# A change to a kernel

A Trainium2 kernel in raw Bass. Each change is traced through the code before it is run; then its result is given, and at the end why.

## The inputs

From the reference program:

~~~python
kernel_name = 'mk_decoder_preln_d1_seqx_r4_a8ff14'
~~~

The reference program's inputs, by name, type and shape:

~~~text
x: float32 [8, 512, 256]
ctx_1024: float32 [8, 512, 256]
L0_attn_Wqkv: float32 [256, 768]
L0_attn_bqkv: float32 [768]
L0_attn_Wln: float32 [256, 256]
L0_attn_bln: float32 [256]
L0_xattn_Wq: float32 [1024, 256]
L0_xattn_bq: float32 [1024]
L0_xattn_Wk: float32 [1024, 256]
L0_xattn_bk: float32 [1024]
L0_xattn_Wv: float32 [1024, 256]
L0_xattn_bv: float32 [1024]
L0_xattn_Wo: float32 [256, 1024]
L0_xattn_bo: float32 [256]
L0_ffn_router_w: float32 [256, 16]
L0_ffn_router_b: float32 [16]
L0_ffn_w1: float32 [16, 256, 512]
L0_ffn_b1: float32 [16, 512]
L0_ffn_w2: float32 [16, 512, 256]
L0_ffn_b2: float32 [16, 256]
~~~

## The kernel

This version passes the check below. Parts that the changes do not touch are left out, as marked.

~~~python
from contextlib import ExitStack
import numpy as np
import concourse.bass as bass
from concourse import mybir
F32 = mybir.dt.float32
F32R = mybir.dt.float32r
BF16 = mybir.dt.bfloat16
I32 = mybir.dt.int32
ACT = mybir.ActivationFunctionType
ALU = mybir.AluOpType
AX = mybir.AxisListType
P = 128
B, S, D = 8, 512, 256
# ... lines 14 to 17 left out
PAIRS = H // 2
E, TOPK, FF = 16, 4, 512
FC = FF // P
TOKENS = B * S
ALL_TILES = TOKENS // P
ROWS = 256
RT = ROWS // P
REGION = TOKENS + ROWS
MOE_TILES = (TOKENS * TOPK + E * (ROWS - 1)) // ROWS
WE = KC * FF
# ... lines 28 to 33 stand in the diff
    def __init__(self, nc, stack, name, events, step=1):
        self.sem = stack.enter_context(nc.semaphore(name))
        self.order = list(events)
        self.value = {event: (i + 1) * step for i, event in enumerate(self.order)}
        self.given = 0
    def of(self, event):
        assert self.order[self.given] == event, (self.sem, self.order[self.given], event)
        self.given += 1
        return self.sem
class Waits:
    def __init__(self, engine):
        self.engine, self.passed = engine, {}
    def wait_ge(self, signal, event, when=True):
        if when and self.passed.get(id(signal), 0) < signal.value[event]:
            self.engine.wait_ge(signal.sem, signal.value[event])
            self.passed[id(signal)] = signal.value[event]
class Phase:
    def __init__(self, nc, stack, sems, name):
        self.nc, self.stack, self.sems, self.name = nc, stack, sems, name
    def sb(self, name, shape, dtype=F32):
        return self.stack.enter_context(self.nc.sbuf_tensor(f"{self.name}_{name}", shape, dtype))
    def bank(self, name):
        return self.stack.enter_context(self.nc.psum_tensor(f"{self.name}_{name}", [P, 512], F32))
    def counts(self, name, events):
        return Signal(self.nc, self.sems, f"{self.name}_{name}", events)
    def landed(self, name, events):
        return Signal(self.nc, self.sems, f"{self.name}_{name}", events, 16)
# ... lines 61 to 67 left out
def over_tiles(row, tiles):
    return row.rearrange("p (a c) -> p a c", a=1).broadcast_to([P, tiles, row.shape[1]])
def over_columns(ap, n):
    return ap.rearrange("p (t a) -> p t a", a=1).broadcast_to([P, ap.shape[1], n])
def first_attention(nc, sems, d, x1_dram, W):
    with ExitStack() as stack:
        p = Phase(nc, stack, sems, "a1")
        sb, signal, landed = p.sb, p.counts, p.landed
# ... lines 76 to 82 left out
        rstd, power = sb("ln_rstd", [P, N_TILES]), sb("ln_power", [P, N_TILES])
# ... lines 84 to 110 left out
        tiles = [(b, t) for b in batches for t in range(N_TILES)]
        blocks = [(b, c) for b in batches for c in range(KC)]
        const = signal("const", ["zero", "ident"])
        ones_set = signal("ones_set", ["power", "ones", "half"])
        stage_in, stage_hi = landed("stage_in", ["wqkv", "wln"]), signal("stage_hi", ["wqkv", "wln"])
        stage_lo = signal("stage_lo", ["wqkv", "wln"])
        bias_in = landed("bias_in", ["bqkv", "bvT", "bln"])
        x_loaded = [landed(f"x_loaded{i}", batches[i::2]) for i in range(2)]
# ... lines 119 to 121 left out
        qk_pe, qk_ev = signal("qk_pe", tiles), signal("qk_ev", tiles)
        v_pe, v_ev, v_hi, v_lo = (signal(n, halves) for n in ("v_pe", "v_ev", "v_hi", "v_lo"))
        qk_st, qk_ag, qk_nm, s2_var, s2_inv = (signal(n, halves) for n in ("qk_st", "qk_ag", "qk_nm", "s2_var", "s2_inv"))
        squared = signal("squared", [(b, t, part) for b, t in tiles for part in ("q", "q4", "k")])
# ... lines 126 to 149 left out
        def sync(sp):
            w = Waits(sp)
            for step, at in plan:
                if step == "find_mean":
# ... lines 154 to 156 left out
                    sp.dma_start(x_in[b % 2][:], d['x'][b].rearrange("(t p) c -> p t c", p=P)
                                 ).then_inc(x_loaded[b % 2].of(b), 16)
# ... lines 159 to 342 left out
        def vector(dve):
# ... lines 344 to 348 left out
            for step, at in plan:
                if step == "find_mean":
                    b = at
                    x = x_in[b % 2]
                    w.wait_ge(x_loaded[b % 2], b)
# ... lines 354 to 362 left out
                    dve.tensor_scalar(rstd[:], mv[:, :, 1], LN_EPS, None, ALU.add).then_inc(x_var.of(b), 1)
# ... lines 364 to 383 left out
                elif step == "project":
# ... lines 385 to 387 left out
                    for t in (2 * u, 2 * u + 1):
# ... lines 389 to 391 left out
                        if t % 2 == 1:
                            w.wait_ge(v_pe, (b, u))
                            w.wait_ge(v_lo, (b - 1, 1), b >= 1)
                            dve.tensor_tensor(v32[:, t - 1:t + 1, :], V[:].rearrange("p (a c) -> p a c", a=2),
                                              over_tiles(bqkv[:, 512:768], 2), op=ALU.add).then_inc(v_ev.of((b, u)), 1)
# ... lines 397 to 401 left out
                elif step == "spread":
# ... lines 403 to 412 left out
                    dve.tensor_scalar(neg_mean[:, js], qk_mv[:, js, 0], -1.0, None, ALU.mult).then_inc(qk_nm.of((b, u)), 1)
# ... lines 414 to 419 left out
                elif step == "scale":
# ... lines 421 to 431 left out
                    dve.tensor_tensor(s4[:, ts], s4[:, ts], aq, op=ALU.mult).then_inc(s4_a.of((b, u)), 1)
# ... lines 433 to 439 left out
                    dve.tensor_tensor(qf[:, ts], s4[:, ts], aq, op=ALU.mult).then_inc(qf_ev.of((b, u)), 1)
# ... lines 441 to 449 left out
                elif step == "state":
# ... lines 451 to 467 left out
                    for c in range(KC):
                        i = dve.tensor_scalar(kv32[:, c, :], KV[:, c * D:(c + 1) * D], knorm[:, c:c + 1], None, ALU.mult)
# ... lines 470 to 472 left out
                elif step == "chunk":
                    name, _ = chunks[at]
                    if name == "WqT":
                        w.wait_ge(chunk_loaded, at)
                        dve.tensor_scalar(chunk_in, chunk_in, HD ** -0.5, None, ALU.mult
                                          ).then_inc(chunk_scaled.of(at), 1)
                elif step == "attend":
                    b = at
                    w.wait_ge(y_pe, (b - 1, 1), b >= 1)
                    for m_ in range(KC):
                        w.wait_ge(yT_hi, (b, m_))
                        dve.scalar_tensor_tensor(yT[1][:, m_, :], QK[m_][:], bvT[:, m_:m_ + 1], f32(yT[0][:, m_, :]),
                                                 op0=ALU.add, op1=sub).then_inc(yT_lo.of((b, m_)), 1)
                elif step == "output":
# ... lines 487 to 489 left out
                    for u, bank in enumerate((Y, V)):
                        ts = slice(2 * u, 2 * u + 2)
                        w.wait_ge(y_pe, (b, u))
                        dve.tensor_tensor(x1[b % 2][:, ts, :], bank[:].rearrange("p (a c) -> p a c", a=2),
                                          xb[b % 3][:, ts, :], op=ALU.add).then_inc(y_ev.of((b, u)), 1)
        def gpsimd(pool):
# ... lines 496 to 498 left out
            pool.affine_select(out=ident[:], in_=ident[:], compare_op=ALU.not_equal, fill=1.0, base=0,
                               pattern=[[-1, P]], channel_multiplier=1).then_inc(const.of("ident"), 1)
            pool.memset(power[:], -0.5).then_inc(ones_set.of("power"), 1)
            pool.memset(ones[:], 1.0).then_inc(ones_set.of("ones"), 1)
            pool.memset(half[:], 0.5).then_inc(ones_set.of("half"), 1)
            for step, at in plan:
                if step == "find_mean":
# ... lines 506 to 508 left out
                    pool.tensor_tensor(rstd[:], rstd[:], power[:], op=ALU.pow).then_inc(x_rstd.of(b), 1)
                elif step == "residual":
                    b = at
                    w.wait_ge(x_loaded[b % 2], b)
                    w.wait_ge(bias_in, "bln")
                    w.wait_ge(y_ev, (b - 3, 1), b >= 3)
                    pool.tensor_tensor(xb[b % 3][:], x_in[b % 2][:], over_tiles(bln[:], N_TILES), op=ALU.add
# ... lines 516 to 528 left out
                elif step == "scale":
# ... lines 530 to 533 left out
                    pool.tensor_tensor(k4[:, ts, :], k2[:, ts, :], k2[:, ts, :], op=ALU.mult).then_inc(k4_ev.of((b, u)), 1)
# ... lines 535 to 549 left out
SCORE_AT = {3: 0, 2: 512, 0: 896, 1: 1024}
# ... lines 551 to 558 left out
BANK_TILES = ((0,), (1, 3), (2,))
ROUTE = ("logits", "top", "shift")
CHOOSE = ("sum", "inv", "prob", "top8", "guard", "marked", "mask", "mask16", "kept", "kept_sum", "kept_inv", "weight",
# ... lines 562 to 568 stand in the diff
    plan += [("transpose_x", (0, 0)), ("transpose_x", (0, 1)), ("project_q", 0)]
    for hh in range(B * H + 2):
        b, h = divmod(hh, H)
        first, second = [], []
        if hh < B * H:
# ... lines 574 to 592 left out
            for i, place in enumerate((1, 4, 7, 10, 13)):
                for later, step in enumerate(("fetch_w2", "split_w2", "store_w2")):
# ... lines 595 to 613 left out
    return plan + [("load_w2", 1), ("output", (b, 0)), ("output", (b, 1)), ("find3", b), ("norm3", b),
                   ("transpose_x3", (b, 0)), ("transpose_x3", (b, 1)), ("route", b), ("choose", b), ("place", b),
                   ("tables", None), ("turn_gates", b), ("add_b2", (b, 0)), ("add_b2", (b, 1))]
def cross_attention(nc, sems, spent, d, x1_dram, out, rows_dram, w2_dram, routing, W, projecting, hold):
    with ExitStack() as stack:
        p = Phase(nc, stack, sems, "xa")
        sb, signal, landed = p.sb, p.counts, p.landed
# ... lines 621 to 629 left out
        rw, rb = sb("rw", [P, KC, E]), sb("rb", [P, E])
        identb, maskb = sb("identb", [P, P], BF16), sb("maskb", [P, P], BF16)
        tri, onesb = sb("tri", [P, P], BF16), sb("onesb", [P, P], BF16)
# ... lines 633 to 638 stand in the diff
                          (("stats", [P, N_TILES, 6]), ("mv", [P, N_TILES, 2]), ("rstd", [P, N_TILES]))) for n in (2, 3)}
        x1 = [cols(f"x1_{i}") for i in range(2)]
        xT = [tuple(upper(f"xT{i}{j}", [P, KC, S]) for j in range(2)) for i in range(2)]
# ... lines 642 to 652 left out
        pads = x1[0][:].rearrange("p t c -> p (t c)")[:, 0:RT * PAY].rearrange("p (a c) -> p a c", c=PAY)
        w2_raw, w2_split = sb("w2_raw", [P, FF]), sb("w2_split", [P, 2, FF], F32R)
        parts2 = list(range(2 * E))
        gates, gatesT = sb("gates", [P, N_TILES, P], F32R), sb("gatesT", [P, S], F32R)
        b2, b2_hi, b2s = xn3[:, 0, 0:D], gatesT[:, 0:D], sb("b2s", [P, D], F32R)
        rows_i = [sb(f"rows{i}", [P, N_TILES, TOPK], I32) for i in range(2)]
# ... lines 659 to 666 left out
        W2 = [hold("w2_hi")]
        heads.close()
# ... lines 669 to 675 stand in the diff
        batches, every = list(range(B)), list(range(B * H))
        blocks = [(b, c) for b in batches for c in range(KC)]
        pairs = list(range(B * PAIRS))
        parts = [(n, j) for n in pairs for j in range(2)]
# ... lines 680 to 686 stand in the diff
        b2_in, b2_ready = landed("b2_in", range(len(GATE_AT))), signal("b2_ready", ["cast", "hi", "lo"])
        x1_in = [landed(f"x1_in{i}", batches[i::2]) for i in range(2)]
        ctx_in, c_hi = landed("ctx_in", batches), signal("c_hi", batches)
# ... lines 690 to 695 left out
        stacked = [landed(f"stacked{i}", [(n, j) for n, j in parts if n % 2 == i]) for i in range(2)]
# ... lines 697 to 705 left out
        x2_out = landed("x2_out", batches)
        id_set = signal("id_set", batches)
        w2_in, w2_out = landed("w2_in", parts2), landed("w2_out", parts2)
# ... lines 709 to 711 left out
        r_dve = signal("r_dve", [(b, n) for b in batches for n in ROUTE + CHOOSE + PLACE] + list(TABLES))
        r_act, r_rows = signal("r_act", batches), signal("r_rows", batches)
        scattered = landed("scattered", [(b, t, k) for b in batches for t in range(N_TILES) for k in range(TOPK)])
        padded = landed("padded", range(E))
        last_scatter = (N_TILES - 1, TOPK - 1)
        bank_of, turn = {}, 0
        freed_by = []
        for step, at in plan:
# ... lines 720 to 726 stand in the diff
                turn += 1
        def bank(step, at):
            return work[bank_of[step, at] % 3]
        def sync(sp):
            w = Waits(sp)
            for step, at in plan:
# ... lines 733 to 770 left out
                elif step == "tables":
                    w.wait_ge(r_dve, "pad")
                    w.wait_ge(pad_set, "id")
                    for e_ in range(E):
                        row = sp.value_load(pad_i[0:1, e_:e_ + 1], min_val=0, max_val=E * REGION - ROWS)
                        sp.dma_start(rows_dram[bass.ds(row, ROWS), :].rearrange("(p a) c -> p a c", p=P), pads
# ... lines 777 to 780 left out
        def tensor(pe):
# ... lines 782 to 788 left out
            for step, at in plan:
                if step == "transpose_x":
                    b, c = at
                    w.wait_ge(ln[2]["norm"], b)
                    PJ = work_bank(step, at)
                    for t in range(N_TILES):
                        m = pe.transpose(PJ[:, t * P:(t + 1) * P], xn[:, t, c * P:(c + 1) * P], ident[:])
                    m.then_inc(x_pe.of(at), 1)
                elif step in ("project_k", "project_q"):
# ... lines 798 to 807 left out
                    PJ = work_bank(step, at)
                    for c in range(KC):
                        for i, (ww, xx) in enumerate(split3(weights, src)):
                            m = pe.matmul(PJ[:], ww[:, c, pr * P:(pr + 1) * P], xx[:, c, :],
                                          start=(c == 0 and i == 0), stop=(c == KC - 1 and i == 2))
                    m.then_inc(projected.of(n), 1)
                elif step == "project_v":
# ... lines 815 to 818 left out
                    PJ = work_bank(step, at)
# ... lines 820 to 840 left out
                elif step == "transpose_probs":
                    hh = at
                    w.wait_ge(s_norm, hh)
                    PJ = work_bank(step, at)
                    for k, target in enumerate((TB[0], TB[1], PJ)):
# ... lines 846 to 864 left out
                elif step == "output":
# ... lines 866 to 868 left out
                    PJ = work_bank(step, at)
                    for t in (2 * u, 2 * u + 1):
                        for pr in range(PAIRS):
                            m = pe.matmul(PJ[:, (t % 2) * D:(t % 2 + 1) * D], oT[:, pr, t * P:(t + 1) * P], WoT[:, pr, :],
                                          start=(pr == 0), stop=(pr == PAIRS - 1))
                    m.then_inc(out_pe.of(at), 1)
                elif step == "transpose_x3":
                    b, c = at
                    w.wait_ge(ln[3]["norm"], b)
                    PJ = work_bank(step, at)
                    for t in range(N_TILES):
                        m = pe.transpose(PJ[:, t * P:(t + 1) * P], xn3[:, t, c * P:(c + 1) * P], ident[:])
                    m.then_inc(x3_pe.of(at), 1)
                elif step == "route":
                    b = at
                    w.wait_ge(x3_ev, (b, KC - 1))
                    PJ = work_bank(step, at)
                    for t in range(N_TILES):
                        for c in range(KC):
                            m = pe.matmul(PJ[:, t * E:(t + 1) * E], xn3T[:, c, t * P:(t + 1) * P], rw[:, c, :],
                                          start=(c == 0), stop=(c == KC - 1))
                    m.then_inc(lg_pe.of(b), 1)
                elif step == "place":
                    b = at
                    w.wait_ge(r_dve, (b, "mask16"))
                    PJ = work_bank(step, at)
                    for t in range(N_TILES + 1):
                        terms = [(tri, t)] if t < N_TILES else []
                        terms += [(onesb, s_) for s_ in range(min(t, N_TILES))]
                        for i, (ww, s_) in enumerate(terms):
                            m = pe.matmul(PJ[:, t * E:(t + 1) * E], ww[:], maskb16[:, s_, :], start=(i == 0),
                                          stop=(i == len(terms) - 1))
                    m.then_inc(pos_pe.of(b), 1)
                elif step == "turn_gates":
                    b = at
                    w.wait_ge(r_dve, (b, "gate_lo"))
                    PJ = work_bank(step, at)
                    for t in range(N_TILES):
                        m = pe.transpose(PJ[:, t * P:(t + 1) * P], f32(gates[:, t, :]), ident[:])
                    m.then_inc(gates_pe.of(b), 1)
                elif step == "add_b2":
# ... lines 910 to 912 left out
                    PJ = work_bank(step, at)
                    for t in (2 * u, 2 * u + 1):
                        m = pe.matmul(PJ[:, (t % 2) * D:(t % 2 + 1) * D], gatesT[:, t * P:(t + 1) * P], b2s[:],
                                      start=True, stop=True)
                    m.then_inc(b2_pe.of(at), 1)
# ... lines 918 to 924 stand in the diff
            w = Waits(act)
            act.dma_start(WoT[:], d['WoT'].rearrange("(k p) n -> p k n", p=P)).then_inc(bias_in.of("WoT"), 16)
# ... lines 927 to 935 left out
            w.wait_ge(const_p, "b2")
            for i, at in enumerate(GATE_AT):
                act.dma_start(b2[at:at + E], d['b2']).then_inc(b2_in.of(i), 16)
            for step, at in plan:
# ... lines 940 to 949 left out
                elif step in ("project_k", "project_q"):
                    n = at
                    PJ, pr = bank(step, at), n % PAIRS
# ... lines 953 to 955 left out
                    for j in range(2):
                        mine = slice(HD * j, HD * j + HD)
                        if step == "project_k":
                            act.activation(ks[n % 2][j][mine, 0, :], PJ[mine, :], ACT.Identity, bias=bkT[mine, pr:pr + 1]
                                           ).then_inc(k_hi.of((n, j)), 1)
                        else:
                            act.activation(qs[n % 2][j][mine, :], PJ[mine, :], ACT.Identity, bias=bqT[mine, pr:pr + 1]
# ... lines 963 to 996 left out
                elif step == "choose":
                    b = at
                    w.wait_ge(r_dve, (b, "shift"))
                    w.wait_ge(const_p, "count")
# ... lines 1001 to 1011 left out
        def vector(dve):
            w = Waits(dve)
            def stats_of(n, b, x):
# ... lines 1015 to 1024 left out
                dve.tensor_scalar(rstd[:], mv[:, :, 1], LN_EPS, None, ALU.add).then_inc(ln[n]["var"].of(b), 1)
# ... lines 1026 to 1032 left out
            for step, at in plan:
# ... lines 1034 to 1037 left out
                elif step == "find2":
# ... lines 1039 to 1041 left out
                    if b == 0:
                        w.wait_ge(bias_in, "rb")
                        dve.tensor_scalar(bqT[:], bqT[:], HD ** -0.5, None, ALU.mult).then_inc(bias_ready.of("bqT"), 1)
                        lo_rows = slice(GATE_AT[2], P)
                        w.wait_ge(b2_in, len(GATE_AT) - 1)
                        dve.tensor_copy(b2_hi, b2).then_inc(b2_ready.of("cast"), 1)
                        w.wait_ge(b2_ready, "cast")
                        dve.tensor_copy(b2s[0:GATE_AT[2], :], b2[0:GATE_AT[2]]).then_inc(b2_ready.of("hi"), 1)
# ... lines 1050 to 1062 left out
                elif step in ("project_k", "project_q"):
                    n = at
                    PJ, pr = bank(step, at), n % PAIRS
# ... lines 1066 to 1090 left out
                elif step == "normalise":
# ... lines 1092 to 1095 left out
                    for i in range(N_TILES):
                        row = prob[hh % 2][:, SCORE_AT[i]:SCORE_AT[i] + (i + 1) * P]
# ... lines 1098 to 1105 left out
                elif step == "output":
# ... lines 1107 to 1112 left out
                    dve.tensor_tensor(x2[:, ts, :], bank(step, at)[:].rearrange("p (a c) -> p a c", a=2),
                                      x1[b % 2][:, ts, :], op=ALU.add).then_inc(x2_ev.of(at), 1)
# ... lines 1115 to 1122 left out
                elif step == "route":
# ... lines 1124 to 1126 left out
                    dve.tensor_tensor(lg[:], bank(step, at)[:, 0:N_TILES * E].rearrange("p (t e) -> p t e", t=N_TILES),
                                      over_tiles(rb[:], N_TILES), op=ALU.add).then_inc(r_dve.of((b, "logits")), 1)
# ... lines 1129 to 1133 left out
                elif step == "choose":
# ... lines 1135 to 1138 left out
                    dve.tensor_reduce(red[:], pr, AX.X, ALU.add).then_inc(r_dve.of((b, "sum")), 1)
# ... lines 1140 to 1142 left out
                    dve.tensor_tensor(pr, pr, over_columns(red[:], E), op=ALU.mult).then_inc(r_dve.of((b, "prob")), 1)
# ... lines 1144 to 1158 left out
                    dve.tensor_tensor(pr, pr, mask[:], op=ALU.mult).then_inc(r_dve.of((b, "kept")), 1)
                    w.wait_ge(r_dve, (b, "kept"))
                    dve.tensor_reduce(red[:], pr, AX.X, ALU.add).then_inc(r_dve.of((b, "kept_sum")), 1)
# ... lines 1162 to 1164 left out
                    dve.tensor_tensor(gate, pr, over_columns(red[:], E), op=ALU.mult).then_inc(r_dve.of((b, "weight")), 1)
                    w.wait_ge(r_dve, (b, "weight"))
                    w.wait_ge(const_p, "gates")
                    w.wait_ge(gates_pe, b - 1, b >= 1)
                    hi, lo, again = (gates[:, :, at_:at_ + E] for at_ in GATE_AT)
# ... lines 1170 to 1177 left out
                elif step == "add_b2":
# ... lines 1179 to 1182 left out
                    dve.tensor_tensor(x2[:, ts, :], bank(step, at)[:].rearrange("p (a c) -> p a c", a=2), x2[:, ts, :],
                                      op=ALU.add).then_inc(b2_ev.of(at), 1)
                elif step == "place":
                    b = at
                    PJ = bank(step, at)
                    w.wait_ge(pos_pe, b)
                    w.wait_ge(const_p, "count")
                    w.wait_ge(r_dve, (b - 1, "count"), b >= 1)
                    dve.tensor_tensor(pos[:], PJ[:, 0:N_TILES * E].rearrange("p (t e) -> p t e", t=N_TILES),
                                      over_tiles(count[:], N_TILES), op=ALU.add).then_inc(r_dve.of((b, "pos")), 1)
                    w.wait_ge(r_dve, (b, "pos"))
                    dve.tensor_tensor(count[:], PJ[:, N_TILES * E:(N_TILES + 1) * E], count[:], op=ALU.add
                                      ).then_inc(r_dve.of((b, "count")), 1)
                    dve.tensor_tensor(key[:], pos[:], over_tiles(ebase[:], N_TILES), op=ALU.add
                                      ).then_inc(r_dve.of((b, "key")), 1)
                    w.wait_ge(r_dve, (b, "key"))
                    dve.tensor_tensor(key[:], key[:], mask[:], op=ALU.mult).then_inc(r_dve.of((b, "key_masked")), 1)
# ... lines 1200 to 1203 left out
                    w.wait_ge(r_dve, (b, "key8"))
                    w.wait_ge(scattered, (b - 2, *last_scatter), b >= 2)
# ... lines 1206 to 1212 stand in the diff
                    dve.memset(one, 1.0).then_inc(r_dve.of("one"), 1)
                    dve.tensor_scalar(scr_i[:], count[:], float(ROWS - 1), None, ALU.add).then_inc(r_dve.of("tiles_up"), 1)
# ... lines 1215 to 1218 left out
                    dve.tensor_copy(tiles, scr_i[:]).then_inc(r_dve.of("tiles"), 1)
                    w.wait_ge(r_dve, "tiles")
                    dve.tensor_tensor_scan(cum, one, tiles, 0.0, ALU.mult, ALU.add).then_inc(r_dve.of("cum"), 1)
                    w.wait_ge(r_dve, "cum")
                    dve.tensor_scalar(hit, cum, number[:, 0:1], None, ALU.is_le).then_inc(r_dve.of("hit"), 1)
                    w.wait_ge(r_dve, "hit")
                    dve.tensor_reduce(owner, hit, AX.X, ALU.add).then_inc(r_dve.of("owner"), 1)
                    w.wait_ge(r_dve, "owner")
                    dve.tensor_tensor(hit, hit, tiles, op=ALU.mult).then_inc(r_dve.of("hit_tiles"), 1)
                    w.wait_ge(r_dve, "hit_tiles")
                    dve.tensor_reduce(before, hit, AX.X, ALU.add).then_inc(r_dve.of("before"), 1)
                    dve.tensor_scalar(some, owner, float(E), None, ALU.is_lt).then_inc(r_dve.of("some"), 1)
                    w.wait_ge(r_dve, "some")
# ... lines 1232 to 1237 stand in the diff
                                             ).then_inc(r_dve.of("row_at"), 1)
                    w.wait_ge(r_dve, "row_at")
                    dve.tensor_tensor(row, row, count[:, 0:1], op=ALU.subtract).then_inc(r_dve.of("row_past"), 1)
                    w.wait_ge(r_dve, "row_past")
                    dve.scalar_tensor_tensor(row, row, some, count[:, 0:1], op0=ALU.mult, op1=ALU.add
                                             ).then_inc(r_dve.of("row_some"), 1)
                    PJ = bank(step, at)
# ... lines 1245 to 1250 stand in the diff
            w.wait_ge(const, "zero")
            pool.affine_select(out=ident[:], in_=ident[:], compare_op=ALU.not_equal, fill=1.0, base=0,
                               pattern=[[-1, P]], channel_multiplier=1).then_inc(const.of("ident"), 1)
# ... lines 1254 to 1257 left out
            pool.affine_select(out=identb[:], in_=identb[:], compare_op=ALU.not_equal, fill=1.0, base=0,
                               pattern=[[-1, P]], channel_multiplier=1).then_inc(mask_set.of("identb"), 1)
            pool.affine_select(out=maskb[:], in_=maskb[:], compare_op=ALU.is_ge, fill=NEG, base=0,
                               pattern=[[-1, P]], channel_multiplier=1).then_inc(mask_set.of("maskb"), 1)
            pool.affine_select(out=tri[:], in_=tri[:], compare_op=ALU.is_ge, fill=0.0, base=-1,
                               pattern=[[1, P]], channel_multiplier=-1).then_inc(mask_set.of("tri"), 1)
            for e_ in range(E):
                i = pool.memset(ebase[:, e_:e_ + 1], float(e_ * REGION + 1))
            i.then_inc(const_p.of("ebase"), 1)
            pool.iota(number[:], [[0, 1]], base=0, channel_multiplier=1, allow_small_or_imprecise_dtypes=True
                      ).then_inc(const_p.of("number"), 1)
            pool.iota(region[:], [[REGION, E]], base=0, channel_multiplier=0, allow_small_or_imprecise_dtypes=True
                      ).then_inc(const_p.of("region"), 1)
            for i_ in range(4):
                pool.memset(probs[:, :, E + i_:E + i_ + 1], float(-1 - i_))
                i = pool.memset(sentinel[:, :, i_:i_ + 1], float(-1 - i_))
            i.then_inc(const_p.of("guards"), 1)
            pool.memset(count[:], 0.0).then_inc(const_p.of("count"), 1)
# ... lines 1276 to 1281 stand in the diff
                    hi, lo = cT[b % 2]
                    w.wait_ge(c_hi, b)
                    w.wait_ge(k_pe, (b - 2) * PAIRS + PAIRS - 1, b >= 2)
                    pool.tensor_tensor(lo[:], ctx32[:], f32(hi[:]), op=ALU.subtract).then_inc(c_lo.of(b), 1)
                elif step in ("find2", "find3"):
                    n, b = int(step[-1]), at
                    w.wait_ge(ln[n]["var"], b)
                    pool.tensor_tensor(norms[n][2][:], norms[n][2][:], power[:], op=ALU.pow
                                       ).then_inc(ln[n]["rstd"].of(b), 1)
                elif step == "norm2":
# ... lines 1292 to 1294 left out
                    pool.tensor_tensor(x1[b % 2][:], x1[b % 2][:], over_tiles(bo[:], N_TILES), op=ALU.add
                                       ).then_inc(x1_bias.of(b), 1)
                elif step == "output" and at == (B - 1, 0):
# ... lines 1298 to 1300 left out
                    pool.iota(pads[:, :, ID:ID + 1].bitcast(I32), [[1, RT]], base=TOKENS, channel_multiplier=RT
                              ).then_inc(pad_set.of("id"), 1)
                elif step == "place":
                    b = at
                    w.wait_ge(scattered, (b - 1, *last_scatter), b >= 1)
                    pool.iota(xn3[:, :, ID:ID + 1].bitcast(I32), [[P, N_TILES]], base=b * S, channel_multiplier=1
# ... lines 1307 to 1318 left out
        with nc.Block() as block:
            block.tensor(tensor)
            block.scalar(scalar)
# ... lines 1322 to 1328 stand in the diff
        sb, signal, landed = p.sb, p.counts, p.landed
        (W2_hi, w2_hi_in), (W2_lo, w2_lo_in) = held["w2_hi"], held["w2_lo"]
        ident = sb("ident", [P, P])
        b1T = sb("b1T", [P, E * FC])
        x_in = [sb(f"x{i}", [P, RT, PAY]) for i in range(NX)]
        xT = [tuple(sb(f"xT{i}{j}", [P, KC, ROWS], F32R) for j in range(2)) for i in range(2)]
        w1_raw = [sb(f"w1_raw{i}", [P, KC, FF]) for i in range(NW)]
# ... lines 1336 to 1339 left out
        y = [sb(f"y{i}", [P, RT, D]) for i in range(NY)]
# ... lines 1341 to 1343 left out
        owner_i, row_i = routing["owner"], routing["first_row"]
        flat = lambda t: t[:].rearrange("p a b -> p (a b)")
        tiles = list(range(MOE_TILES))
        halves = [(j, u) for j in tiles for u in range(FC // 2)]
# ... lines 1348 to 1354 stand in the diff
        h_pe, gelu, h_hi, h_lo = (signal(n, halves) for n in ("h_pe", "gelu", "h_hi", "h_lo"))
        y_pe, y_ev = signal("y_pe", tiles), signal("y_ev", tiles)
        plan = [("load_x", j) for j in range(4)] + [("load_w1", j) for j in range(NW)]
        plan += [("split_w1", 0), ("split_w1", 1), ("load_w1", NW), ("transpose", 0)]
        for j in range(MOE_TILES + 1):
            plan += [(step, at) for step, at in (("load_w1", j + 4), ("load_x", j + 4), ("transpose", j + 1), ("hidden", j),
                                                 ("split_w1", j + 2), ("results", j - 1)) if 0 <= at < MOE_TILES]
        def sync(sp):
            w = Waits(sp)
            sp.dma_start(b1T[:], d['b1T']).then_inc(b1_in.of(0), 16)
            for step, j in plan:
# ... lines 1366 to 1372 stand in the diff
                elif step == "load_w1":
                    w.wait_ge(w1_hi, j - NW, j >= NW)
                    w.wait_ge(w1_lo, j - NW, j >= NW)
                    own = sp.value_load(owner_i[0:1, j:j + 1], min_val=0, max_val=E - 1)
                    sp.dma_start(w1_raw[j % NW][:], d['w1'][bass.ds(own, 1)].rearrange("a (k p) n -> p (a k) n", p=P)
                                 ).then_inc(w1_loaded[j % NW].of(j), 16)
        def tensor(pe):
            w = Waits(pe)
            w.wait_ge(const, "ident")
            for step, j in plan:
                if step == "transpose":
                    bank = XB[j % 2]
                    w.wait_ge(x_loaded[j % NX], j)
                    w.wait_ge(x_lo, j - 2, j >= 2)
                    for c in range(KC):
                        for a in range(RT):
                            m = pe.transpose(bank[:, c * ROWS + a * P:c * ROWS + (a + 1) * P],
                                             x_in[j % NX][:, a, c * P:(c + 1) * P], ident[:])
                    m.then_inc(t_pe.of(j), 1)
                elif step == "hidden":
# ... lines 1393 to 1396 left out
                    for u in range(FC // 2):
                        bank = HB[2 * (j % 2) + u]
                        w.wait_ge(gelu, (j - 2, u), j >= 2)
                        for f in (2 * u, 2 * u + 1):
                            terms = [(ww, xx, c) for c in range(KC) for ww, xx in split3(w1[j % 2], xT[j % 2])]
                            for i, (ww, xx, c) in enumerate(terms):
# ... lines 1403 to 1405 left out
                elif step == "results":
# ... lines 1407 to 1410 left out
                    own = pe.value_load(owner_i[0:1, j:j + 1], min_val=0, max_val=E - 1)
                    for a in range(RT):
                        terms = [(hh, W2, f) for f in range(FC) for hh, W2 in split3(hT[j % 2], (W2_hi, W2_lo))]
                        for i, (hh, W2, f) in enumerate(terms):
# ... lines 1415 to 1420 left out
        def scalar(act):
            w = Waits(act)
            for step, j in plan:
# ... lines 1424 to 1428 left out
                elif step == "hidden":
                    w.wait_ge(b1_ev, j)
                    for u in range(FC // 2):
# ... lines 1432 to 1438 left out
                        w.wait_ge(gelu, (j, u))
                        w.wait_ge(y_pe, j - 2, j >= 2)
# ... lines 1441 to 1447 stand in the diff
                        i = act.activation(y[j % NY][:, a, :], YB[j % 2][:, a * D:(a + 1) * D], ACT.Copy,
                                           scale=x_in[j % NX][:, a, bass.ds(own + GATE, 1)])
                    i.then_inc(y_ev.of(j), 1)
        def vector(dve):
            w = Waits(dve)
            for step, j in plan:
                if step == "split_w1":
                    w.wait_ge(w1_loaded[j % NW], j)
                    w.wait_ge(b1_in, 0)
                    w.wait_ge(h_pe, (j - 2, FC // 2 - 1), j >= 2)
                    dve.tensor_copy(flat(w1[j % 2][0]), flat(w1_raw[j % NW])).then_inc(w1_hi.of(j), 1)
                    w.wait_ge(w1_hi, j)
                    dve.tensor_tensor(flat(w1[j % 2][1]), flat(w1_raw[j % NW]), f32(flat(w1[j % 2][0])),
                                      op=ALU.subtract).then_inc(w1_lo.of(j), 1)
                    w.wait_ge(gelu, (j - 2, FC // 2 - 1), j >= 2)
                    own = dve.value_load(owner_i[0:1, j:j + 1], min_val=0, max_val=E - 1)
# ... lines 1464 to 1474 left out
        def gpsimd(pool):
            w = Waits(pool)
            pool.memset(ident[:], 0.0).then_inc(const.of("zero"), 1)
            w.wait_ge(const, "zero")
            pool.affine_select(out=ident[:], in_=ident[:], compare_op=ALU.not_equal, fill=1.0, base=0,
# ... lines 1480 to 1493 stand in the diff
            block.vector(vector)
            block.gpsimd(gpsimd)
            block.sync(sync)
def decoder_layer(nc, d, out):
    with ExitStack() as stack:
# ... lines 1499 to 1508 left out
        spent = range(first.num, early.enter_context(nc.semaphore("spent")).num + 1)
        sb = lambda n, shape, dt=F32: stack.enter_context(nc.sbuf_tensor("routing_" + n, shape, dt))
# ... lines 1511 to 1516 stand in the diff
            tile = stack.enter_context(nc.sbuf_tensor("experts_" + name, [P, E * WE], F32R, side="right"))
            held[name] = tile, Signal(nc, stack, name + "_loaded", range(E), 16)
            return held[name]
        cross_attention(nc, stack, spent, d, x1_dram, out, rows_dram, w2_dram, routing, W, projecting, hold)
        early.close()
        experts(nc, stack, d, rows_dram, out, routing, held)
def kernel(**inputs):
# ... lines 1524 to 1529 left out
    own |= {n: take(f"L0_ffn_{n}") for n in ("router_w", "router_b", "w1", "w2", "b2")}
# ... lines 1531 to 1542 left out
~~~

## The check

Each version is built for the chip and then run in the instruction-level simulator with its race detector on. The run must end, and the outputs must be finite and agree with the reference within bounds. A version can fail by a data race, a semaphore race, a deadlock, NaN or inf, wrong values, a read of memory that it has not written, or a refusal by the build. The simulator fills memory that was never written with NaN and refuses most reads of bytes that still belong to an earlier tile.

## Change 1, to the kernel above

~~~diff
--- before.py
+++ after.py
@@ -28,6 +28,8 @@
 ID, GATE = D, D + 1
 PAY = D + 1 + E
 GATE_AT = (0, 32, 64)
+NY = 3
+ADD_STEP = 16 * RT
 LN_EPS, EPS_SUM, EPS_NORM = 1e-5, 1e-7, 1e-12
 NEG = -1e30
 class Signal:
@@ -562,7 +564,8 @@
           "gate_hi", "gate_again", "gate_lo")
 PLACE = ("pos", "count", "key", "key_masked", "key8")
 TABLES = ("pad", "one", "tiles_up", "tiles_i", "tiles", "cum", "hit", "owner", "hit_tiles", "before", "some",
-          "owner_some", "row", "row_up", "row_at", "row_past", "row_some", "owner_out", "row_out")
+          "owner_some", "row", "row_used", ("meets", 1), ("meets", 2), "row_up", "row_at", "row_past", "row_some", "owner_out", "row_out",
+          ("landed", 1), ("landed", 2))
 def attention_plan():
     plan = [("load", 0), ("split_ctx", 0), ("find2", 0), ("norm2", 0), ("project_k", 0)]
     plan += [("project_v", (0, t)) for t in range(N_TILES)]
@@ -633,6 +636,7 @@
         ebase = sb("ebase", [P, E])
         probs, sentinel = sb("probs", [P, N_TILES, E + 4]), sb("sentinel", [P, N_TILES, 4])
         number, region = sb("number", [P, 1]), sb("region", [1, E])
+        landed_before = sb("landed_before", [1, -(-MOE_TILES // NY) * NY])
         count = routing["count"]
         power = sb("power", [P, N_TILES])
         norms = {n: tuple(sb(f"ln{n}_{part}", shape) for part, shape in
@@ -669,7 +673,7 @@
         W2.append(hold("w2_lo"))
         scr = sb("scr", [P, 4, E])
         scr_i, pad_i = sb("scr_i", [P, E], I32), sb("pad_i", [1, E], I32)
-        of_tile = sb("of_tile", [P, 4])
+        of_tile = sb("of_tile", [P, 6])
         SB = [p.bank(f"S{i}") for i in range(3)]
         TB = [p.bank(f"T{i}") for i in range(2)]
         work = [p.bank(f"work{i}") for i in range(3)]
@@ -680,7 +684,7 @@
         of_scores = [(hh, i) for hh in every for i in (3, 2, 1, 0)]
         v_tiles = [at for step, at in plan if step == "project_v"]
         const, mask_set = signal("const", ["zero", "ident"]), signal("mask_set", ["fill", "identb", "maskb", "tri"])
-        const_p = signal("const_p", ["ebase", "number", "region", "guards", "count", "power", "b2", "gates"])
+        const_p = signal("const_p", ["ebase", "number", "region", "guards", "count", "power", "b2", "gates", "landed"])
         pad_set = signal("pad_set", ["zero", "id"])
         bias_in = landed("bias_in", ["WoT", "bqT", "bkT", "bv", "bo", "rw", "rb"])
         bias_ready = signal("bias_ready", ["bqT"])
@@ -720,7 +724,7 @@
             by = {"turn_gates": (gates_ev, at), "add_b2": (b2_ev, at), "transpose_x": (x_lo, at), "project_k": (k_lo, (at, 1)), "project_q": (q_lo, (at, 1)),
                   "project_v": (v_ev, at), "transpose_probs": (t_dve, at), "weigh": (o_ev, at), "output": (x2_ev, at),
                   "transpose_x3": (x3_ev, at), "route": (r_dve, (at, "logits")), "place": (r_dve, (at, "count")),
-                  "tables": (r_dve, "row_out")}.get(step)
+                  "tables": (r_dve, ("landed", 2))}.get(step)
             if by is not None:
                 bank_of[step, at] = turn
                 freed_by.append(by)
@@ -918,7 +922,7 @@
                 elif step == "tables":
                     w.wait_ge(r_dve, "row_some")
                     PJ = work_bank(step, at)
-                    for i, column in enumerate((0, 2)):
+                    for i, column in enumerate((0, 2, 4, 5)):
                         m = pe.transpose(PJ[0:1, i * P:(i + 1) * P], of_tile[:, column:column + 1], ident[:])
                     m.then_inc(tables_pe.of(0), 1)
         def scalar(act):
@@ -1206,7 +1210,7 @@
                     dve.tensor_scalar(rows_i[b % 2][:], key8[:, :, 0:TOPK], -1.0, None, ALU.add).then_inc(r_rows.of(b), 1)
                 elif step == "tables":
                     tiles, cum, one, hit = (scr[:, i, :] for i in range(4))
-                    owner, before, row, some = (of_tile[:, i:i + 1] for i in range(4))
+                    owner, before, row, some, meets_1, meets_2 = (of_tile[:, i:i + 1] for i in range(6))
                     w.wait_ge(const_p, "count")
                     w.wait_ge(r_dve, (B - 1, "count"))
                     dve.tensor_tensor(pad_i[:], count[0:1, :], region[:], op=ALU.add).then_inc(r_dve.of("pad"), 1)
@@ -1232,6 +1236,12 @@
                     dve.tensor_tensor(owner, owner, some, op=ALU.mult).then_inc(r_dve.of("owner_some"), 1)
                     dve.tensor_tensor(row, number[:], before, op=ALU.subtract).then_inc(r_dve.of("row"), 1)
                     w.wait_ge(r_dve, "row")
+                    dve.tensor_tensor(row, row, some, op=ALU.mult).then_inc(r_dve.of("row_used"), 1)
+                    w.wait_ge(r_dve, "row_used")
+                    for back, meets in ((1, meets_1), (2, meets_2)):
+                        dve.tensor_scalar(meets, row, float(back - 1), float(ADD_STEP), ALU.is_le, ALU.mult
+                                          ).then_inc(r_dve.of(("meets", back)), 1)
+                    w.wait_ge(r_dve, ("meets", 2))
                     dve.tensor_scalar(row, row, float(ROWS), None, ALU.mult).then_inc(r_dve.of("row_up"), 1)
                     w.wait_ge(r_dve, "row_up")
                     dve.scalar_tensor_tensor(row, owner, float(REGION), row, op0=ALU.mult, op1=ALU.add
@@ -1245,6 +1255,12 @@
                     w.wait_ge(tables_pe, 0)
                     dve.tensor_copy(routing["owner"][:], PJ[0:1, 0:MOE_TILES]).then_inc(r_dve.of("owner_out"), 1)
                     dve.tensor_copy(routing["first_row"][:], PJ[0:1, P:P + MOE_TILES]).then_inc(r_dve.of("row_out"), 1)
+                    w.wait_ge(const_p, "landed")
+                    for back in (1, 2):
+                        dve.tensor_tensor(routing["landed"][back - 1][:, back:MOE_TILES],
+                                          PJ[0:1, (1 + back) * P + back:(1 + back) * P + MOE_TILES],
+                                          landed_before[:, 0:MOE_TILES - back], op=ALU.add
+                                          ).then_inc(r_dve.of(("landed", back)), 1)
         def gpsimd(pool):
             w = Waits(pool)
             pool.memset(ident[:], 0.0).then_inc(const.of("zero"), 1)
@@ -1276,6 +1292,8 @@
             pool.memset(power[:], -0.5).then_inc(const_p.of("power"), 1)
             pool.memset(b2, 0.0).then_inc(const_p.of("b2"), 1)
             pool.memset(f32(gates[:]), 0.0).then_inc(const_p.of("gates"), 1)
+            pool.iota(landed_before[:].rearrange("a (n y) -> a n y", y=NY), [[ADD_STEP, -(-MOE_TILES // NY)], [0, NY]], base=0,
+                      channel_multiplier=0, allow_small_or_imprecise_dtypes=True).then_inc(const_p.of("landed"), 1)
             for step, at in plan:
                 if step == "split_ctx" and at > 0:
                     b = at
@@ -1322,7 +1340,7 @@
             block.vector(vector)
             block.gpsimd(gpsimd)
             block.sync(sync)
-NX, NW, NY = 6, 3, 3
+NX, NW = 6, 3
 def experts(nc, sems, d, rows_dram, out, routing, held):
     with ExitStack() as stack:
         p = Phase(nc, stack, sems, "ex")
@@ -1348,7 +1366,8 @@
         const = signal("const", ["zero", "ident"])
         b1_in = landed("b1_in", [0])
         x_loaded = [landed(f"x_loaded{i}", tiles[i::NX]) for i in range(NX)]
-        added = landed("added", [(j, a) for j in tiles for a in range(RT)])
+        added = [landed(f"added{i}", [(j, a) for j in tiles[i::NY] for a in range(RT)]) for i in range(NY)]
+        clear = signal("clear", tiles[NY + 2:])
         t_pe, x_hi, x_lo = (signal(n, tiles) for n in ("t_pe", "x_hi", "x_lo"))
         w1_hi, w1_lo, b1_ev = (signal(n, tiles) for n in ("w1_hi", "w1_lo", "b1_ev"))
         w1_loaded = [landed(f"w1_loaded{i}", tiles[i::NW]) for i in range(NW)]
@@ -1366,7 +1385,7 @@
                 if step == "load_x":
                     w.wait_ge(t_pe, j - NX, j >= NX)
                     w.wait_ge(y_ev, j - NX, j >= NX)
-                    w.wait_ge(added, (j - NX, RT - 1), j >= NX)
+                    w.wait_ge(added[j % NY], (j - NX, RT - 1), j >= NX)
                     row = sp.value_load(row_i[0:1, j:j + 1], min_val=0, max_val=E * REGION - ROWS)
                     sp.dma_start(x_in[j % NX][:], rows_dram[bass.ds(row, ROWS), :].rearrange("(p a) c -> p a c", p=P)
                                  ).then_inc(x_loaded[j % NX].of(j), 16)
@@ -1441,7 +1460,7 @@
                         act.activation(hT[j % 2][0][:, fs, :], h32[:, fs, :], ACT.Copy).then_inc(h_hi.of((j, u)), 1)
                 elif step == "results":
                     w.wait_ge(y_pe, j)
-                    w.wait_ge(added, (j - NY, RT - 1), j >= NY)
+                    w.wait_ge(added[j % NY], (j - NY, RT - 1), j >= NY)
                     w.wait_ge(x_loaded[j % NX], j)
                     own = act.value_load(owner_i[0:1, j:j + 1], min_val=0, max_val=E - 1)
                     for a in range(RT):
@@ -1480,14 +1499,25 @@
                                pattern=[[-1, P]], channel_multiplier=1).then_inc(const.of("ident"), 1)
             for step, j in plan:
                 if step == "results":
+                    w.wait_ge(x_loaded[j % NX], j)
+                    earlier = [j - back for back in (1, 2) if j >= back]
+                    if j <= NY + 1:
+                        for before in earlier:
+                            w.wait_ge(added[before % NY], (before, RT - 1))
+                    else:
+                        values = [pool.value_load(routing["landed"][j - before - 1][0:1, j:j + 1], min_val=ADD_STEP,
+                                                  max_val=added[before % NY].value[before, RT - 1]) for before in earlier]
+                        for before, value in zip(earlier, values):
+                            pool.wait_ge(added[before % NY].sem, value)
+                        pool.sem_inc(clear.of(j), 1)
+                        w.wait_ge(clear, j)
                     w.wait_ge(y_ev, j)
-                    w.wait_ge(x_loaded[j % NX], j)
-                    w.wait_ge(added, (j - 1, RT - 1), j >= 1)
                     for a in range(RT):
                         pool.indirect_dma_start(out, bass.IndirectOffsetOnAxis(x_in[j % NX][:, a, ID:ID + 1].bitcast(I32), 0),
                                                 y[j % NY][:, a, :], None, compute_op=ALU.add
-                                                ).then_inc(added.of((j, a)), 16)
-            w.wait_ge(added, (MOE_TILES - 1, RT - 1))
+                                                ).then_inc(added[j % NY].of((j, a)), 16)
+            for j in tiles[-NY:]:
+                w.wait_ge(added[j % NY], (j, RT - 1))
         with nc.Block() as block:
             block.tensor(tensor)
             block.scalar(scalar)
@@ -1511,6 +1541,7 @@
         routing = {}
         routing["count"] = sb("count", [P, E])
         routing["owner"] = sb("owner", [1, MOE_TILES], I32)
+        routing["landed"] = [sb(f"landed{i}", [1, MOE_TILES], I32) for i in range(2)]
         routing["first_row"] = sb("first_row", [1, MOE_TILES], I32)
         held = {}
         def hold(name):
~~~

### Trace

1. Hunks in order.
   - Constants: `NY = 3` moves up and `ADD_STEP = 16 * RT` = 32 is added.
   - `TABLES`: adds `row_used`, `("meets", 1)`, `("meets", 2)` and `("landed", 1)`, `("landed", 2)`.
   - SBUF: `landed_before` [1, 81] is new, `of_tile` goes from 4 to 6 columns, and `routing["landed"]` becomes two [1, 79] I32 tiles.
   - `const_p` gains `landed`. The tables bank is now freed by `("landed", 2)`.
   - PE transposes four columns instead of two. DVE gains the `row_used`, `meets` and `landed` work. Pool gains an `iota`.
   - Experts: `added` becomes three semaphores and `clear` is new. The waits in `sync`, `scalar` and `gpsimd` follow, and the Pool scatter waits by loaded values.

2. Constants. TOKENS = 4096, so MOE_TILES = (16384 + 16·255)//256 = 20464//256 = 79. `-(-79 // 3) * 3` = 81. RT is defined above the new `ADD_STEP` line, and the later `NX, NW = 6, 3` leaves NY global at 3. No name is used before its definition.

3. Event order, since `of` asserts it. DVE gives `owner_some`, `row`, `row_used`, meets 1, meets 2, `row_up`, `row_at`, `row_past`, `row_some`, `owner_out`, `row_out`, landed 1, landed 2. The list is the same. In `const_p`, `landed` follows `gates`, and the `iota` follows the memset of `gates`. `clear` is `tiles[5:]`, and `clear.of(j)` runs only in the else branch of `if j <= NY + 1`, so j = 5..78: 74 events in order. No assertion trips.

4. DVE chain. Does `row *= some` change the first row? For a used tile, some = 1 and nothing changes. For an unused one, row becomes 0 and owner is already 0. `row_past` then gives −count and `row_some` multiplies it by 0 and adds count, as before. Hazards: `row_used` follows `wait_ge(r_dve, "row")`, which covers `some`. The meets ops follow the wait on `row_used`. `row_up` overwrites `row` only after the wait on `("meets", 2)`. The Trainium skill's warning that a same-engine read after a write needs a semaphore is met at each link.

5. PE and PSUM. Columns 0, 2, 4, 5 land at PJ columns 0, 128, 256, 384, each 128 wide, filling exactly the 512 fp32 of one bank. PE waits on `row_some`, which comes after both meets, and the counter is in DVE order, so columns 4 and 5 are written. The DVE reads start at (1+1)·128 + 1 = 257 for meets_1 and 384 + 2 = 386 for meets_2, matching. Each op takes one PSUM and one SBUF input on partition 0, which the Trainium skill's PSUM page allows for VectorE. Widths are 79−back on all three operands. The next user of this bank waits for `("landed", 2)`, so reuse is ordered, and DVE reaches that event without needing a later PE step: `const_p` comes from Pool's opening.

6. `landed_before`. The pattern `[[32, 27], [0, 3]]` on `[1, 27, 3]` puts 32·(i//3) at i. The written 81 entries cover the read of 0..77. It is fp32 and small integers, so conversion to I32 is exact. Entries 0..back−1 of `routing["landed"]` stay unwritten. Are they read? Pool reads column j only for j ≥ 5. No.

7. Values on the three semaphores. Event (t, 1) on `added[t % 3]` has value 16·2·(t//3 + 1) = 32·(t//3) + 32. `landed[back−1][j]` = 32·((j−back)//3) + (32 if meets). So a meeting tile waits for the earlier tile to finish, and a non-meeting one waits only for that semaphore's previous tile. For j = 5: before = 4 gives 32 or 64, before = 3 gives 32 or 64; min_val 32 and max_val 64 hold. For j = 40: before 39 gives 416 or 448 with max 448. For j = 78: before 77 (25) gives 800 or 832, before 76 gives 800 or 832. The loaded values stay within their declared ranges.

8. Can tiles that share output rows now overlap? This matters because the Trainium skill states that accumulating DMAs on the same bytes lose updates unless a semaphore wait separates them. `row` is the tile's index inside its expert. If row = 0, `row <= 0` and `row <= 1` both hold and j waits for j−1 and j−2. If row = 1, j−1 is of the same expert and only j−2 is waited for in full. If row ≥ 2, all three tiles share an expert. A token's top-4 choices are distinct experts, so tiles of one expert hold different tokens. Pads begin at the expert's count, so only its last tile has them, and an earlier tile of the same expert has none. Unused tiles have row 0 and wait for both.

9. What of tile j−3 and older? Scalar waits `added[j % NY], (j - NY, RT - 1)` before writing y and incrementing `y_ev`, and Pool waits `y_ev` j. (j−3)%3 = j%3, so j−3 has landed. By the same rule j−4 landed before y_ev(j−1), which Pool passed for j−1. Hence at most j, j−1 and j−2 are in flight. For j = 1..4 the static branch waits for the one or two preceding tiles in full.

10. Can a wait be met by the wrong increments? On one semaphore, tile t and t+3 never overlap: t+3 is issued after t's full 32. Within one tile the two DMAs share a semaphore, but every wait is at a multiple of 32, needing both. Therefore 32·k can be reached only by the first k tiles, and the race of two in-flight slots on one semaphore, which the Trainium skill warns of, does not arise. `clear` is incremented and awaited only by Pool, in order, and its increment stands after the register waits in program order.

11. Slot reuse. `load_x` j waits `added[j % NY], (j - 6, 1)`, and 6 is a multiple of 3, so the index tile is not overwritten while a scatter reads it. Pool's `x_loaded` wait has only moved earlier; `load_x` j does not depend on results j, so no cycle forms. The tail waits for tiles 76, 77, 78, one per semaphore, and each implies all earlier ones. Nothing stays outstanding.

12. `routing["landed"]` crosses phases: DVE writes it in the `cross_attention` block and Pool loads it in the next, exactly the situation of `owner`, which other engines load with no printed wait. The ending of that block is not printed as a barrier, but `first_row` carries the same dependency.

13. Space. Experts grows by 632 bytes per partition for the two landed tiles. Visible pieces: W2 pair 131072, x 13104, xT 8192, w1_raw 12288, y 6144, ident and b1T 768. `w1`, `h32` and `hT` are in left-out lines, so a total cannot be formed. Cross attention grows by about 1 KiB. The semaphores grow by three; `early.close()` returns a range before experts starts.

14. Weighing. The riskiest new access is the scatter of j beside the unfinished scatter of j−1; the `is_le` thresholds limit it to tiles of one expert, and the unchanged passing pair (j, 0), (j, 1) is likewise unordered on `out`. Residual doubts are a register operand in `pool.wait_ge`, `sem_inc`, and the space margin, none decided by printed lines. The forecast is a pass.

Verdict before the run: it passes the check (chance of passing: 77 in 100).

### Result

The version passed the check. It also gave the right result on a Trainium2 chip.

## Why change 1 passed

A near version failed with a data race:

~~~text
PsumBankConflict: PSUM bank conflict (core 0): PE WRITE(xa_work2) and the earlier DVE READ(xa_work2) both use PSUM bank 7, partitions 0-31, and nothing orders them: the earlier instruction is DVE instruction #2766 and engine PE is only synchronized with DVE instructions through #2764.
Prior Instruction I-16120 : DVE TensorTensor out=[dt.int32@routing_landed1_set+2:[[79, 1], [1, 77]]] in=[dt.float32@xa_work2_set+386:[[512, 1], [1, 77]], dt.float32@xa_landed_before_set:[[81, 1], [1, 77]]] op=AluOpType.add  update:S[xa_r_dve]++1
[cut]
~~~

From that version to this one:

~~~diff
--- before.py
+++ after.py
@@ -565,5 +565,5 @@
 PLACE = ("pos", "count", "key", "key_masked", "key8")
 TABLES = ("pad", "one", "tiles_up", "tiles_i", "tiles", "cum", "hit", "owner", "hit_tiles", "before", "some",
-          "owner_some", "row", ("meets", 1), ("meets", 2), "row_up", "row_at", "row_past", "row_some", "owner_out", "row_out",
+          "owner_some", "row", "row_used", ("meets", 1), ("meets", 2), "row_up", "row_at", "row_past", "row_some", "owner_out", "row_out",
           ("landed", 1), ("landed", 2))
 def attention_plan():
@@ -725,5 +725,5 @@
                   "project_v": (v_ev, at), "transpose_probs": (t_dve, at), "weigh": (o_ev, at), "output": (x2_ev, at),
                   "transpose_x3": (x3_ev, at), "route": (r_dve, (at, "logits")), "place": (r_dve, (at, "count")),
-                  "tables": (r_dve, "row_out")}.get(step)
+                  "tables": (r_dve, ("landed", 2))}.get(step)
             if by is not None:
                 bank_of[step, at] = turn
@@ -1237,4 +1237,6 @@
                     dve.tensor_tensor(row, number[:], before, op=ALU.subtract).then_inc(r_dve.of("row"), 1)
                     w.wait_ge(r_dve, "row")
+                    dve.tensor_tensor(row, row, some, op=ALU.mult).then_inc(r_dve.of("row_used"), 1)
+                    w.wait_ge(r_dve, "row_used")
                     for back, meets in ((1, meets_1), (2, meets_2)):
                         dve.tensor_scalar(meets, row, float(back - 1), float(ADD_STEP), ALU.is_le, ALU.mult
~~~

The change lets DVE read the tables bank twice more, after `row_out`: the two `tensor_tensor` ops that write `routing["landed"]` read `PJ` from columns 257 and 386. The bank's free event therefore had to move, and `"tables": (r_dve, ("landed", 2))` moves it to the last of those reads.

The near version kept `"tables": (r_dve, "row_out")`. Its message names the second `landed` op: output `routing_landed1_set+2`, input `xa_work2_set+386`, which is 3·128 + 2. PE was synchronized through DVE #2764 and the read is #2766. `row_out`, `("landed", 1)`, `("landed", 2)` in sequence fit 2764, 2765, 2766. The message does not name the PE instruction. With `% 3` banks, the third turn after `tables` is `add_b2` of `(b, 1)`, so its matmul is the likely writer. The rule, from the message and the PSUM skill page, is that two engines must not use one bank and quadrant unordered.

The other new risk, a scatter beside an unfinished one, is closed by the `is_le` thresholds: only tiles of one expert overlap, and `row_used` makes unused tiles wait for both predecessors. The near version also lacked `row_used`; what that alone would do is not run.

The trace in hindsight. The forecast was right. Step 5 decided it: it said that the bank's next user, which it did not name, waits for `("landed", 2)`, the very event the near version's line lacked, though step 14 ranked the scatter overlap as the riskiest access. Steps 7 to 10 rightly close that overlap.

Step 5 rests on `work_bank`, whose body is not printed. Step 12 rests on the unprinted block ending, and step 13 could not total the space. The pass settles the doubts of step 14 for the check: the register wait, `sem_inc` and the space are accepted. The stated chip run gave the right result.

To carry over. When a change adds reads of a PSUM bank that rotates among steps, check that the event which frees the bank for the next TensorE write covers every read of the bank, the new ones included.
